# Two residual layers: spectral mixing, four-direction row scan, expert feed-forward

A Trainium2 kernel in raw Bass, and a series of changes to it. Each change is traced through the code, then its result is given.

The kernel normalises its input, mixes it through a two-dimensional spectrum, adds a residual, runs a top-8 expert layer, normalises again, scans a banded convolution over the rows in four directions, and runs a second expert layer. SBUF is cut into the fixed regions `RA`, `RB`, `RCD` and `RE`, which successive phases reuse under different views, and `PS` holds the eight PSUM banks. PE does the transposes and matmuls, ACT and DVE drain PSUM and do the pointwise work, Pool squares, archives rows and adds convolution output, and SP and Pool issue the data moves, apart from one table load that ACT issues. In the scan, ACT seeds a bank with the bias, PE accumulates three banded products onto it, DVE adds the rectified sum to the source row in a four-slot `state`, and another engine archives that row. Every order between engines is an explicit semaphore count, so each wait must be at least the number of increments made by the work it needs, and a number that is reached.

## The inputs

The reference program's inputs, by name, type and shape:

~~~text
x: float32 [8, 32, 64, 64]
L0_conv_w1_real: float32 [32, 32, 32, 32]
L0_conv_w1_imag: float32 [32, 32, 32, 32]
L0_conv_w2_real: float32 [32, 32, 32, 32]
L0_conv_w2_imag: float32 [32, 32, 32, 32]
L0_ffn_gate_w: float32 [16, 32]
L0_ffn_gate_b: float32 [16]
L0_ffn_weight1: float32 [16, 33, 128]
L0_ffn_weight2: float32 [16, 129, 32]
L1_conv_w_d: float32 [32, 32, 9]
L1_conv_b_d: float32 [32]
L1_conv_w_u: float32 [32, 32, 9]
L1_conv_b_u: float32 [32]
L1_conv_w_r: float32 [32, 32, 9]
L1_conv_b_r: float32 [32]
L1_conv_w_l: float32 [32, 32, 9]
L1_conv_b_l: float32 [32]
L1_ffn_gate_w: float32 [16, 32]
L1_ffn_gate_b: float32 [16]
L1_ffn_weight1: float32 [16, 33, 128]
L1_ffn_weight2: float32 [16, 129, 32]
~~~

## The kernel

This version passes the check below. Parts that the changes do not touch are left out, as marked.

~~~python
from contextlib import ExitStack
import numpy as np
import concourse.bass as bass
from concourse import mybir
B, C, H, W = 8, 32, 64, 64
P = 128
BL, BH = P // C, B * C // P
TOK = H * W
KY = W // 2
NE, NHID = 16, 128
Q = 4
HO = H // Q
TAPS = 9
NT = TOK // P
BANK = 512
NW = 4
WRUN = W // NW
MO = P // 2
CHAINS = ((0, 4), (4, 8))
OC = P // 2
SEEDS = ((0, 1), (1, 2))
KYC = 4
NCH = KY // KYC
X8 = H // 2 // Q
WCOLS = 2 * X8 * KYC * 2 * C
NF = BH * TOK
LN_C_EPS, LN_T_EPS = (1e-6, 1e-6), 1e-5
MASKED = -3.0e38
F32 = mybir.dt.float32
BF16 = mybir.dt.bfloat16
ALU = mybir.AluOpType
ACT = mybir.ActivationFunctionType
AX_X = mybir.AxisListType.X
def build_kernel(nc, x_in, dft, wspec, conv_w, conv_b, gate_w, gate_b, w1, w2, b2, own, out):
    with ExitStack() as ctx:
        def sb(name, shape, dt=F32):
            return ctx.enter_context(nc.sbuf_tensor(name, shape, dt))
        def sem(name):
            return ctx.enter_context(nc.semaphore(name))
        RA, RB, RCD = sb("RA", [P, NF]), sb("RB", [P, NF]), sb("RCD", [P, 2 * NF])
        RC, RD = RCD[:, 0:NF], RCD[:, NF:2 * NF]
        RE = sb("RE", [P, 3 * WCOLS])
        PS = ctx.enter_context(nc.psum_tensor("PS", [P, 8, BANK], F32))
# ... lines 44 to 72 left out
        s_xc, s_sqp = sem("centred_copied"), sem("squared_pool")
        s_std, s_rec, s_nrm = sem("std_ready"), sem("rstd_ready"), sem("ln_normed")
        s_full, s_da, s_dd = sem("group_full"), sem("group_drained_act"), sem("group_drained_dve")
        s_f2, s_xba, s_xbd = sem("spectrum_full"), sem("xb_written_act"), sem("xb_written_dve")
        s_mix, s_ma, s_md = sem("mixed"), sem("mix_drained_act"), sem("mix_drained_dve")
        s_t0, s_t1 = sem("products_re_turned"), sem("products_im_turned")
        s_tmp, s_comb = sem("products_im_copied"), sem("products_combined")
        s_tf, s_td = sem("turned_full"), sem("turned_drained")
        s_df, s_dr = sem("dft_h_full"), sem("dft_h_drained")
        s_if1, s_res = sem("image_full"), sem("residual_added")
        s_pr, s_lg = sem("projected"), sem("logits_scaled")
        s_ld, s_pm = sem("logits_drained"), sem("top8_of_quarter")
        s_mx, s_nm, s_rep = sem("top8_found"), sem("negmax_ready"), sem("top8_replaced")
        s_exp, s_rs, s_msk = sem("exps_ready"), sem("rsum_ready"), sem("weights_masked")
        s_ord = sem("weights_ordered")
        s_wt, s_wtd = sem("weights_turned"), sem("weights_scaled")
        s_rt, s_rr = sem("rsum_turned"), sem("rsum_row_copied")
        s_rb, s_rp = sem("rsum_spread"), sem("rsum_rep_copied")
        s_pl, s_pc = sem("pooled_full"), sem("pooled_copied")
        s_h, s_g = sem("hidden_full"), sem("gelu_done")
# ... lines 93 to 104 left out
        N_SET, N_PAR = 5, 7
        def blk(region, n):
            return region[:, n * P:(n + 1) * P]
        def banks(b0, nb):
            return PS[:, b0:b0 + nb, :].rearrange("p k c -> p (k c)")
        XB = RB[:, :].rearrange("p (s x z r q b) -> p s x z r q b", s=2, x=X8, z=2 * KYC, r=2, q=Q)
        Z = RCD[:, :].rearrange("p (c x w n) -> p c x w n", c=NCH, x=X8, w=2)
        V = RA[:, :].rearrange("p (c x a r n) -> p c x a r n", c=NCH, x=X8, a=2, r=2)
        V_of_b = RA[:, :].rearrange("p (c m b) -> p c m b", c=NCH, b=B)
        WR = RE[:, :].rearrange("p (s a x y n) -> p s a x y n", s=3, a=2, x=X8, y=KYC)
        imtmp = RE[:, 0:2 * 1024].rearrange("p (s n) -> p s n", s=2)
        square = RE[:, 2 * WCOLS:3 * WCOLS].rearrange("p (s n) -> p s n", s=2)
        LT = RD[:, 0:TOK].rearrange("p (t h n) -> p t h n", h=BH, t=NT)
        L = (RB[:, 0:TOK], RC[:, 0:TOK])
        L2, E = RD[:, 0:TOK], RD[:, TOK:2 * TOK]
        WTOK = RE[:, 0:WCOLS].rearrange("p (t n) -> p t n", t=NT)
        XW = RD.rearrange("p (i b o v) -> p i b o v", i=Q, b=B, o=HO)
        XV = RE[:, 0:NF].rearrange("p (j b o v) -> p j b o v", j=Q, b=B, o=HO)
        XF = RB[:, :].rearrange("p (v j b o) -> p (v j) b o", v=HO, j=Q, b=B)
        CO = RD.rearrange("p (k i w t o) -> p k i w t o", k=NW, i=Q, w=WRUN, t=BH)
        X3 = RA[:, :].rearrange("p (k t i w o) -> p k t i w o", k=NW, t=BH, i=Q, w=WRUN)
        state = RE[:, 2 * WCOLS + 3072:2 * WCOLS + 3072 + 4 * B * (HO + 2)].rearrange(
            "p (s b v) -> p s b v", s=4, b=B)
        def by_run(ap, k):
            return ap.rearrange("p (o i w) -> p i w o", o=HO, i=Q)[:, :, W - WRUN * (k + 1):W - WRUN * k, :]
        G_T1 = 0
        G_LT = (8, 12)
        LN0, EX0 = (0, 16), (8, 24)
        POOL_GROUPS = (1, 3, 5)
        LNS, EXS = (0, 13), (8, 21)
        def slot(j):
            return banks(2 * (j % 4), 2)
        def wait_drained(eng, j):
            eng.wait_ge(s_da, j // 2 + 1)
            if j >= 1:
                eng.wait_ge(s_dd, (j + 1) // 2)
        def wait_one_drained(eng, j):
            eng.wait_ge(s_dd if j % 2 else s_da, j // 2 + 1)
        def turn_slot(g):
            return banks(2 * (g % 2), 2)
        def dft_slot(g):
            return banks(4 + 2 * (g % 2), 2)
        def f1_pairs(g, i):
            o = RC.rearrange("p (t k r h) -> p t h r k", t=BH, k=KY, r=2)[:, g // 4, 16 * (g % 4):16 * (g % 4) + 16]
            return [(o, i.rearrange("p (h r k) -> p h r k", r=2, k=KY))]
        def t1_pairs(j):
            g = j - G_T1
            return [(RA[:, 1024 * g:1024 * g + 1024], slot(j))]
        def xb_pairs(c, first):
            pairs = []
            for bl in (first, first + 1):
                for q in range(Q):
                    i = PS[C * bl:C * bl + C, 2 * (c % 2):2 * (c % 2) + 2, :].rearrange(
                        "p h (z q r x) -> p q h z r x", q=Q, r=2, x=X8)
                    o = XB[C * q:C * q + C, c % 2, :, :, :, q].rearrange("p x z r (h b) -> p b h z r x", h=BH)
                    pairs.append((o[:, bl], i[:, q]))
            return pairs
        def z_bank(c, k):
            return RCD[:, 2048 * c + BANK * k:2048 * c + BANK * (k + 1)]
        def t2_pairs(c):
            pairs = []
            for bh in range(BH):
                o = RB[:, :].rearrange("p (t k b o) -> p t b k o", t=BH, k=KY, b=BL)[:, bh, :, KYC * c:KYC * c + KYC]
                i = turn_slot(c)[:, BANK * bh:BANK * (bh + 1)].rearrange("p (b y o) -> p b y o", b=BL, y=KYC)
                pairs.append((o, i))
            return pairs
        def if2_pairs(g):
            o = RD.rearrange("p (t h r k) -> p t k r h", t=BH, h=H, r=2)[:, g % 2, 8 * (g // 2):8 * (g // 2) + 8]
            return [(o, dft_slot(g).rearrange("p (k r h) -> p k r h", k=8, r=2))]
        def t3_pairs(g):
            return [(RB[:, 1024 * g:1024 * g + 1024], turn_slot(g))]
        def xw_pairs(g, i):
            i = i.rearrange("p (b o i v) -> p i b o v", b=BL, o=4, i=Q)
            return [(XW[:, k, :, 4 * (g % 4):4 * (g % 4) + 4, :].rearrange("p (b t) o v -> p t b o v", t=BH)[:, g // 4],
                     i[:, k]) for k in range(Q)]
        FED = (5, 9)
        def ln_slot(g):
            return banks(2 * (g % 4), 2)
        def lt_pair(l, j):
            g = j - G_LT[l]
            if l == 0:
                return L[0][:, 1024 * g:1024 * g + 1024], slot(j)
            return by_run(L[1], g), slot(j).rearrange("p (i w o) -> p i w o", i=Q, w=WRUN)
        def part(x, l, g):
            if l == 0:
                return x[:, 1024 * g:1024 * g + 1024]
            return x.rearrange("p (h w) -> p h w", w=W)[:, :, W - WRUN * (g + 1):W - WRUN * g]
        CW = (E, RC[:, TOK:2 * TOK])
        def centred(l, g):
            return RB[:, 1024 * (7 - g):1024 * (8 - g)] if l else RA[:, 1024 * g:1024 * g + 1024]
        def row_count(s, t):
            return 127 * (s // 2) + 63 * (s % 2) + t + 1
        def state_count(s, t, c):
            return len(CHAINS) * (row_count(s, t) - 1) + c + 1
        def seed_of(c):
            return next(i for i, (c0, c1) in enumerate(SEEDS) if c0 <= c < c1)
        def state_slot(s, u):
            return (u + 3 * (s % 2)) % 4
        def conv_bank(s, u, c):
            b0, b1 = CHAINS[c]
            c0, c1 = SEEDS[seed_of(c)]
            bank = 2 * c0 + (s + u + 1) % 2 * (c1 - c0) + c - c0
            return PS[:, bank, 0:(b1 - b0) * HO].rearrange("p (b v) -> p b v", v=HO)
        def archive_row(eng, s, q, u):
            eng.wait_ge(s_st, state_count(s, Q * q + u, len(CHAINS) - 1))
            return row_at(DST[s], s, q, u), state[:, state_slot(s, u), :, 1:1 + HO]
        def row_at(image, s, q, u):
            if s % 2:
                q, u = HO - 1 - q, Q - 1 - u
            if image is XF:
                return XF[:, Q * q + u]
            if image is XW:
                return XW[:, u, :, q, :]
            return XV[:, u, :, :, q]
        SRC, DST = (XW, XW, XV, XF), (XW, XW, XF, XF)
        MOVED = (5, 5, 4, 2)
        def on_pool(n, m):
            return m == 3 or (m == 2 and n % 2 == 0)
        def wait_columns(eng, j):
            share = sum(on_pool(j, i) for i in range(Q))
            eng.wait_ge(s_ph[j], 16 * (Q * len(MOVED) - share))
            eng.wait_ge(s_php[j], 16 * share)
        def move_rows(eng, n, mine, sems):
            o1 = HO - sum(MOVED[:n])
            o0 = o1 - MOVED[n]
            eng.wait_ge(s_arc, 63 + 63 - Q * o0)
            for j in range(Q):
                for i in range(Q):
                    if mine(j, i):
                        eng.dma_start(XV[C * i:C * i + C, j, :, o0:o1, :],
                                      XW[C * j:C * j + C, i, :, o0:o1, :]).then_inc(sems[j], 16)
        def move_columns(eng, v0, v1, mine, done):
            k = NW - 1 - v0 // (HO // NW)
            w0 = Q * v0 % WRUN
            eng.wait_ge(s_arl, 63 - Q * v0)
            for i in range(Q):
                for bl in range(BL):
                    if mine(i, bl):
                        eng.dma_start(CO[C * bl:C * bl + C, k, i, w0:w0 + Q * (v1 - v0)],
                                      XF[C * i:C * i + C, Q * v0:Q * v1, BH * bl:BH * bl + BH, :]
                                      ).then_inc(done, 16)
        def add_conv(eng, k, bh, done):
            eng.tensor_tensor(X3[:, k, bh], CO[:, k, :, :, bh], by_run(RC[:, TOK * bh:TOK * (bh + 1)], k),
                              ALU.add).then_inc(done, 1)
        block = ctx.enter_context(nc.Block())
        @block.sync
        def _(sp):
            for g in range(8):
                sp.dma_start(RA[:, 1024 * g:1024 * g + 1024], x_in[:, 1024 * g:1024 * g + 1024]).then_inc(s_x[g], 16)
            for c in range(2):
                sp.dma_start(RE[:, WCOLS * c:WCOLS * (c + 1)], wspec[c]).then_inc(s_wc[c], 16)
            for o, i in ((conv_sb, conv_w), (convb_sb, conv_b), (gate_sb, gate_w), (gateb_sb, gate_b),
                         (w2_sb, w2), (b2_sb, b2), (own_sb, own)):
                sp.dma_start(o[:], i).then_inc(s_par, 16)
            sp.dma_start(w1_sb[:], w1[0]).then_inc(s_w1[0], 16)
            for c in range(2, NCH):
                if c == 2:
                    sp.wait_ge(s_sum, 8)
                else:
                    sp.wait_ge(s_mix, 4 * (c - 2))
                sp.dma_start(RE[:, WCOLS * (c % 3):WCOLS * (c % 3 + 1)], wspec[c]).then_inc(s_wc[c % 3], 16)
            sp.wait_ge(s_t0, NCH)
            sp.wait_ge(s_t1, NCH)
            sp.dma_start(RC, x_in).then_inc(s_xr, 16)
            sp.wait_ge(s_h, 1)
            sp.dma_start(w1_sb[:], w1[1]).then_inc(s_w1[1], 16)
            for n in range(len(MOVED)):
                move_rows(sp, n, lambda j, i: n < len(MOVED) - 1 or not on_pool(j, i), s_ph)
            for k in range(3):
                move_columns(sp, 12 - 4 * k, 16 - 4 * k, lambda i, bl: True, s_co[k])
            move_columns(sp, 0, 4, lambda i, bl: not on_pool(i, bl), s_co[3])
            for i in range(2 * NW):
                halves = out.rearrange("p (k t a n) -> p k a t n", k=NW, t=BH, a=2)
                done = RA[:, :].rearrange("p (k t a n) -> p k a t n", k=NW, t=BH, a=2)
                sp.wait_ge(s_ad, 16 + 2 * (i + 1))
                sp.dma_start(halves[:, i // 2, i % 2], done[:, i // 2, i % 2]).then_inc(s_out, 16)
            sp.wait_ge(s_out, 16 * 2 * NW)
        @block.gpsimd
        def _(pool):
            pool.memset(RB[:, :], 0.0).then_inc(s_zero, 1)
            def squares(l):
                for g in POOL_GROUPS:
                    pool.wait_ge(s_xc, 8 * l + g + 1)
                    pool.wait_ge(s_sum, EX0[l] + g - 1)
                    xc = centred(l, g)
                    pool.tensor_tensor(square[:, 1, 0:1024], xc, xc, ALU.mult).then_inc(s_sqp, 1)
            squares(0)
            pool.memset(state, 0.0).then_inc(s_pad, 1)
            def archive(s, q, u):
                o, i = archive_row(pool, s, q, u)
                pool.tensor_copy(o, i).then_inc(s_arc, 1)
            for s in range(3):
                if s == 2:
                    move_rows(pool, len(MOVED) - 1, on_pool, s_php)
                    wait_columns(pool, 0)
                    pool.tensor_copy(XF[:, 0], XV[:, 0, :, :, 0])
                for r in range(1, H):
                    archive(s, r // Q, r % Q)
            for k in range(NW - 2):
                pool.wait_ge(s_co[k], 16 * Q * BL)
                for bh in range(BH):
                    add_conv(pool, k, bh, s_x3)
            move_columns(pool, 0, 4, on_pool, s_cop)
            squares(1)
        @block.tensor
        def _(pe):
            def group(j, ins, rhs):
                for n, lhs in enumerate(ins):
                    if rhs is None:
                        m = pe.transpose(blk(slot(j), n), lhs, ident)
                    else:
                        m = pe.matmul(blk(slot(j), n), lhs, rhs, start=True, stop=True)
                m.then_inc(s_full, 1)
            def centre_group(ln, g):
                if ln == 0:
                    pe.wait_ge(s_x[g], 16)
                else:
                    pe.wait_ge(s_ad, 2 * g + 2 if g < 2 else 16)
                if g >= 4:
                    pe.wait_ge(s_fd, 8 * ln + g - 3)
# ... lines 325 to 332 left out
            def norm_tokens(ln, follow):
                def follower(g):
                    pe.wait_ge(s_nrm, 8 * ln + g + 1)
                    follow(g).then_inc(s_ff, 1)
                if ln == 1:
                    follower(0)
                for g in range(2 * ln, 4):
                    centre_group(ln, g)
                for g in range(ln, 8):
                    follower(g)
                    if 1 <= g < 5:
                        centre_group(ln, g + 3)
            def keep_warm(bank, n):
                for _ in range(n):
                    pe.matmul(PS[:, bank, 0:P], warm[:, :], warm[:, :], start=True, stop=True)
# ... lines 348 to 350 left out
            def dft_w(g):
                for n in range(8):
                    m = pe.matmul(blk(ln_slot(g), n), blk(RD, 8 * g + n), fwd_w, start=True, stop=True)
                return m
# ... lines 355 to 379 left out
            def mix(c):
# ... lines 381 to 383 left out
                for k in range(4):
                    if c >= 1:
                        pe.wait_ge(s_md if k < 2 else s_ma, 2 * (c - 1) + k % 2 + 1)
                    for n in range(8):
                        x, y = divmod(8 * k + n, KYC)
# ... lines 389 to 401 left out
            for c in range(NCH):
                if c == 0:
                    pe.wait_ge(s_xbd, NCH)
                    pe.wait_ge(s_xba, NCH)
                pe.wait_ge(s_md, 2 * NCH if c else 2)
                pe.wait_ge(s_ma, 2 * NCH if c else 2)
                for w, full, read in ((1, s_t1, s_tmp), (0, s_t0, s_comb)):
                    if c >= 2:
# ... lines 410 to 414 left out
            def turn(g, ins):
                for n, lhs in enumerate(ins):
                    m = pe.transpose(blk(turn_slot(g), n), lhs, ident)
                m.then_inc(s_tf, 1)
            def turn_spectrum(c):
                pe.wait_ge(s_comb, max(c + 1, NCH - 1))
                if c >= 2:
                    pe.wait_ge(s_td, c - 1)
                turn(c, [V_of_b[:, c, :, b] for b in range(B)])
            def dft_h(g):
                pe.wait_ge(s_td, 2 * (g // 2) + 2)
                if g >= 2:
                    pe.wait_ge(s_dr, g - 1)
                for n in range(8):
                    m = pe.matmul(blk(dft_slot(g), n), blk(RB, KY * (g % 2) + 8 * (g // 2) + n), inv_h,
                                  start=True, stop=True)
                m.then_inc(s_df, 1)
# ... lines 432 to 440 left out
            def turn_image(g):
                if g == 0:
                    pe.wait_ge(s_dr, 7)
                if g == 4:
                    pe.wait_ge(s_dr, 8)
                pe.wait_ge(s_td, 8 + max(g - 1, 0))
                turn(g, [blk(RD, 8 * g + n) for n in range(8)])
            def dft_w_back(g):
                pe.wait_ge(s_td, 8 + g + 1)
                if g < 2:
                    pe.wait_ge(s_dr, 7 + g)
                else:
                    pe.wait_ge(s_res, g - 1)
                for n in range(8):
                    m = pe.matmul(blk(dft_slot(g), n), blk(RB, 8 * g + n), inv_w, start=True, stop=True)
                m.then_inc(s_if1, 1)
# ... lines 457 to 462 left out
            def experts(l):
                if l == 0:
                    pe.wait_ge(s_gpc, 2)
                    pe.wait_ge(s_res, 6)
                    keep_warm(0, 16)
                    pe.wait_ge(s_res, 8)
                if l == 1:
                    pe.wait_ge(s_st, state_count(3, H - 1, len(CHAINS) - 1))
                for g in range(8):
                    if l == 1:
                        if g < 4:
                            pe.wait_ge(s_x3, 2 * (g // 2) + 2)
                        else:
                            pe.wait_ge(s_x3d, g - 3)
                    if g >= 2:
                        pe.wait_ge(s_xc, 8 * l + g - 1)
                    for n in range(8):
                        t, bh = 8 * (g // 2) + n, g % 2
                        src = blk(RC, bh * NT + t) if l == 0 else blk(RA, 8 * g + n)
                        m = pe.matmul(PS[:, 4 * (g % 2) + n // 2, 192 * (n % 2):192 * (n % 2) + 192], src,
                                      proj[:, l, :], start=True, stop=True)
                    m.then_inc(s_pr, 1)
                for g in range(4):
                    pe.wait_ge(s_lg, 8 * l + 2 * g + 2)
                    if g % 2 == 0:
                        pe.wait_ge(s_xc, 8 * l + 7 + g // 2)
                    group(G_LT[l] + g, [LT[:, 8 * g + n].rearrange("p h n -> p (h n)") for n in range(8)], None)
                pe.wait_ge(s_ld, 4 * l + 4)
                keep_warm(0, 110)
                pe.wait_ge(s_rs, l + 1)
                pe.transpose(PS[0:1, 6, 0:P], rsum[:, :], ident).then_inc(s_rt, 1)
                def pool_tokens(g):
                    pe.wait_ge(s_wtd, 4 * l + g + 1)
                    for t in range(8 * g, 8 * g + 8):
                        for bh in range(BH):
                            xc = blk(centred(l, 2 * (t // 8) + bh), t % 8)
                            for a in range(2):
                                own_rows = slice(MO * a, MO * (a + 1))
                                own_cols = slice(MO * bh + 2 * NE * a, MO * bh + 2 * NE * (a + 1))
                                m = pe.matmul(PS[own_rows, 4 + bh, own_cols], xc[:, own_rows], WTOK[:, t, own_cols],
                                              start=(t == 0), stop=(t == NT - 1))
                    return m
                for g in range(4):
                    pe.wait_ge(s_ord if l else s_msk, g + 1)
                    if g >= 2:
                        pe.wait_ge(s_wtd, 4 * l + g - 1)
                    for n in range(8):
                        m = pe.transpose(blk(banks(2 * (g % 2), 2), n), blk(CW[l], 8 * g + n), ident)
                    m.then_inc(s_wt, 1)
                    if g < 2:
                        keep_warm(7, 14)
                    if g == 1 + 2 * l:
                        pe.wait_ge(s_rr, l + 1)
                        pe.matmul(PS[0:C, 7, 0:P], ones[:, :], rs_row[:, :], start=True, stop=True).then_inc(s_rb, 1)
                    if g >= 1:
                        pool_tokens(g - 1)
                pool_tokens(3).then_inc(s_pl, 1)
                keep_warm(3, 16)
                pe.wait_ge(s_pc, l + 1)
                pe.wait_ge(s_w1[l], 16)
                for e in range(NE):
                    for a in range(2):
                        units = slice(MO * a, MO * (a + 1))
# ... lines 526 to 539 left out
                for k in range(16):
# ... lines 541 to 547 left out
                    pe.matmul(PS[:, 4 + k % 4, :], espread[:, BL * bh:BL * bh + BL, :].rearrange("p b o -> p (b o)"), rhs,
                              start=True, stop=True).then_inc(s_sc, 1)
                    if l == 0 and k in FED:
                        centre_group(1, FED.index(k))
            experts(0)
            def turn_rows(g):
                for n in range(8):
                    bl, hb = divmod(n, 2)
                    m = pe.transpose(blk(ln_slot(g), n), blk(RA, 8 * g + BL * hb + bl), ident)
                return m
            norm_tokens(1, turn_rows)
            pe.wait_ge(s_fd, 16)
            pe.wait_ge(s_pad, 1)
            for bank in range(2 * len(CHAINS)):
                m = pe.matmul(PS[:, bank, 0:P], warm[:, :], warm[:, :], start=True, stop=True)
            m.then_inc(s_bits, 1)
            for s in range(4):
                def step(q, u):
                    for c, (b0, b1) in enumerate(CHAINS):
                        pe.wait_ge(s_st, state_count(s, Q * q + u - 1, c))
                        if c == SEEDS[seed_of(c)][0]:
                            pe.wait_ge(s_seed, len(SEEDS) * (63 * s + Q * q + u - 1) + seed_of(c) + 1)
                        for d in range(3):
                            prev = state[:, state_slot(s, u - 1), b0:b1, d:d + HO]
                            for o in range(0, P, OC):
                                m = pe.matmul(conv_bank(s, u, c)[o:o + OC], conv_sb[:, s, d, o:o + OC], prev,
                                              start=False, stop=(d == 2), skip_group_check=True)
                        m.then_inc(s_cv, 1)
                for r in range(1, H):
                    step(r // Q, r % Q)
            experts(1)
        @block.scalar
        def _(act):
            act.dma_start(dft_sb[:], dft).then_inc(s_dft, 16)
            def root(n, first, width, eps):
                act.wait_ge(s_sum, n + 1)
                act.activation(std[:, first:first + width], sums[:, first:first + width], ACT.Sqrt, bias=eps,
                               scale=1.0 / C).then_inc(s_std, 1)
            def norm_tokens(ln, pairs):
                def drain_follower(g):
                    act.wait_ge(s_ff, 8 * ln + g + 1)
                    for o, i in pairs(g, ln_slot(g)):
                        m = act.copy(o, i)
                    m.then_inc(s_fd, 1)
                for g in range(8):
# ... lines 593 to 597 left out
                    if LN0[ln] + g >= 2:
                        act.wait_ge(s_sum, LN0[ln] + g - 1)
                    act.activation(square[:, g % 2, 0:1024], ln_slot(g), ACT.Square).then_inc(s_sq, 1)
                    if ln == 1 and g < 2:
                        root(LN0[1] + g, 32 * g, 32, eps_sb[:, 0:1])
# ... lines 603 to 607 left out
            def drain(j, pairs):
                act.wait_ge(s_full, j + 1)
                for o, i in pairs(j):
                    m = act.copy(o, i)
                m.then_inc(s_da, 1)
# ... lines 613 to 616 left out
            def spread(c):
                act.wait_ge(s_f2, c + 1)
                if c == 0:
                    act.wait_ge(s_zero, 1)
                if c >= 2:
                    act.wait_ge(s_mix, 4 * (c - 1))
                for o, i in xb_pairs(c, 2):
                    m = act.copy(o, i)
                m.then_inc(s_xba, 1)
            spread(0)
            for c in range(NCH):
                if c + 1 < NCH:
                    spread(c + 1)
                for k in (2, 3):
                    act.wait_ge(s_mix, 4 * c + k + 1)
                    act.copy(z_bank(c, k), PS[:, 4 + k, :]).then_inc(s_ma, 1)
            for c in range(NCH):
                act.wait_ge(s_t1, c + 1)
                if c >= 2:
                    act.wait_ge(s_comb, c - 1)
                act.copy(imtmp[:, c % 2, :], banks(4 * (c % 2) + 2, 2)).then_inc(s_tmp, 1)
            for first, pairs in ((0, t2_pairs), (8, t3_pairs)):
                for g in range(8):
# ... lines 640 to 643 left out
            def experts(l):
                for g in range(8):
                    act.wait_ge(s_pr, 8 * l + g + 1)
                    xc = PS[:, 4 * (g % 2):4 * (g % 2) + 4, 0:384].rearrange("p k (j n) -> p k j n", j=2)[:, :, :, 0:P]
                    t0, bh = 8 * (g // 2), g % 2
                    raw = PS[:, 4 * (g % 2):4 * (g % 2) + 4, 0:384].rearrange("p k (j n) -> p k j n", j=2)[:, :, :, P:]
                    act.copy(LT[:, t0:t0 + 8, bh, :].rearrange("p (k j) n -> p k j n", j=2), raw)
                    if g not in POOL_GROUPS:
                        act.wait_ge(s_sum, EX0[l] + g - 1)
                        act.activation(square[:, g % 2, 0:1024].rearrange("p (k j n) -> p k j n", k=4, j=2), xc,
                                       ACT.Square).then_inc(s_sq, 1)
                    act.copy(centred(l, g).rearrange("p (k j n) -> p k j n", k=4, j=2), xc).then_inc(s_xc, 1)
                    if g >= 1:
                        root(EX0[l] + g - 1, 32 * (g - 1), 32, eps_sb[:, 1:2])
                root(EX0[l] + 7, 224, 32, eps_sb[:, 1:2])
                for j in range(G_LT[l], G_LT[l] + 4):
                    act.wait_ge(s_full, j + 1)
                    o, i = lt_pair(l, j)
                    act.activation(o, i, ACT.Identity, bias=gateb_sb[:, l:l + 1]).then_inc(s_ld, 1)
                act.wait_ge(s_nm, l + 1)
                act.activation(E, L[l], ACT.Exp, bias=negmax[:, :], accum_out=expsum[:, :]).then_inc(s_exp, 1)
                if l == 1:
                    for k in range(NW):
                        act.wait_ge(s_msk, 4 + k + 1)
                        act.copy(CW[1][:, 1024 * k:1024 * k + 1024].rearrange("p (i w o) -> p i w o", i=Q, w=WRUN),
                                 by_run(E, k)).then_inc(s_ord, 1)
                        if k == 0:
                            act.wait_ge(s_rt, l + 1)
                            act.copy(rs_row[:, :], PS[0:1, 6, 0:P]).then_inc(s_rr, 1)
                else:
                    act.wait_ge(s_rt, l + 1)
                    act.copy(rs_row[:, :], PS[0:1, 6, 0:P]).then_inc(s_rr, 1)
                act.wait_ge(s_rb, l + 1)
                act.copy(rs_rep[:, :], PS[0:C, 7, 0:P]).then_inc(s_rp, 1)
                act.wait_ge(s_h, l + 1)
                act.activation(hid[:, :, :].rearrange("p e b -> p (e b)"), PS[:, 6, 0:P], ACT.Gelu).then_inc(s_g, 1)
            act.wait_ge(s_par, 16 * N_PAR)
            experts(0)
            norm_tokens(1, xw_pairs)
            def seed(s, u, i):
                c0, c1 = SEEDS[i]
                n = (CHAINS[c0][1] - CHAINS[c0][0]) * HO
                first = 2 * c0 + (s + u + 1) % 2 * (c1 - c0)
                banks_of = PS[:, first:first + c1 - c0, 0:n]
                act.copy(banks_of, convb_sb[:, s:s + 1].unsqueeze(2).to_broadcast([P, c1 - c0, n])).then_inc(s_seed, 1)
            act.wait_ge(s_bits, 1)
            for u in (1, 2):
                for i in range(len(SEEDS)):
                    seed(0, u, i)
            for s in range(4):
                def step(q, u, after):
                    if after < 4:
                        for i, (c0, c1) in enumerate(SEEDS):
                            act.wait_ge(s_st, state_count(s, Q * q + u, c1 - 1))
                            seed(after, u if after == s else u - 1, i)
                    if s == 3:
                        o, i = archive_row(act, s, q, u)
                        act.copy(o, i).then_inc(s_arl, 1)
                for r in range(1, H):
                    step(r // Q, r % Q, s if r < H - 2 else s + 1)
            experts(1)
        @block.vector
        def _(dve):
# ... lines 707 to 711 left out
            def norm_tokens(ln):
                def total(g):
                    dve.wait_ge(s_sq, LNS[ln] + g + 1)
                    dve.tensor_reduce(sums[:, 32 * g:32 * g + 32],
                                      square[:, g % 2, 0:1024].rearrange("p (a c) -> p a c", c=C), AX_X,
                                      ALU.add).then_inc(s_sum, 1)
                def norm(g):
                    r = rstd[:, 32 * g:32 * g + 32]
                    dve.wait_ge(s_std, LN0[ln] + g + 1)
                    dve.reciprocal(r, std[:, 32 * g:32 * g + 32]).then_inc(s_rec, 1)
                    dve.wait_ge(s_rec, LN0[ln] + g + 1)
                    if ln == 0:
                        m = dve.tensor_tensor(RD[:, 1024 * g:1024 * g + 1024].rearrange("p (a c) -> p a c", c=C),
# ... lines 725 to 735 left out
                def add_experts(first, last):
                    for k in range(first, last):
                        x2 = RC[:, BANK * k:BANK * (k + 1)]
                        dve.wait_ge(s_sc, k + 1)
                        dve.tensor_tensor(x2, PS[:, 4 + k % 4, :], x2, ALU.add).then_inc(s_ad, 1)
# ... lines 741 to 763 left out
            def drain(j, pairs):
                dve.wait_ge(s_full, j + 1)
                for o, i in pairs(j):
                    m = dve.tensor_copy(o, i)
                m.then_inc(s_dd, 1)
            norm_tokens(0)
            dve.wait_ge(s_gp, 1)
            dve.tensor_copy(proj[:, :, P:], PS[:, 6:8, 0:BL * NE]).then_inc(s_gpc, 1)
            for j in range(G_T1 + 1, G_T1 + 8, 2):
                drain(j, t1_pairs)
            def spread(c):
                dve.wait_ge(s_f2, c + 1)
                if c == 0:
                    dve.wait_ge(s_zero, 1)
                if c >= 2:
                    dve.wait_ge(s_mix, 4 * (c - 1))
                for o, i in xb_pairs(c, 0):
                    m = dve.tensor_copy(o, i)
                m.then_inc(s_xbd, 1)
            spread(0)
            for c in range(NCH):
                if c + 1 < NCH:
                    spread(c + 1)
                for k in (0, 1):
                    dve.wait_ge(s_mix, 4 * c + k + 1)
                    dve.tensor_copy(z_bank(c, k), PS[:, 4 + k, :]).then_inc(s_md, 1)
            dve.tensor_copy(proj[:, :, 0:P], centre.unsqueeze(1).to_broadcast([P, 2, P])).then_inc(s_gpc, 1)
            for c in range(NCH):
                dve.wait_ge(s_t0, c + 1)
# ... lines 793 to 808 left out
            def experts(l):
                def total(g):
                    if g in POOL_GROUPS:
                        dve.wait_ge(s_sqp, 3 * l + g // 2 + 1)
                    else:
                        dve.wait_ge(s_sq, EXS[l] + (g + 1) // 2 + 1)
                    dve.tensor_reduce(sums[:, 32 * g:32 * g + 32],
                                      square[:, g % 2, 0:1024].rearrange("p (a c) -> p a c", c=C), AX_X,
                                      ALU.add).then_inc(s_sum, 1)
                def scale(g):
                    t0, bh = 8 * (g // 2), g % 2
                    r = rstd[:, :].rearrange("p (t h b) -> p h t b", h=BH, b=BL)[:, bh, t0:t0 + 8, :]
                    dve.wait_ge(s_std, EX0[l] + g + 1)
                    dve.reciprocal(r, std[:, 32 * g:32 * g + 32].rearrange("p (t b) -> p t b", b=BL)
                                   ).then_inc(s_rec, 1)
                    dve.wait_ge(s_rec, EX0[l] + g + 1)
                    lt = LT[:, t0:t0 + 8, bh, :].rearrange("p t (b e) -> p t b e", e=NE)
                    dve.tensor_tensor(lt, lt, r.unsqueeze(3).to_broadcast([P, 8, BL, NE]), ALU.mult).then_inc(s_lg, 1)
                if l == 1:
                    dve.wait_ge(s_co[NW - 2], 16 * Q * BL)
                    add_conv(dve, NW - 2, 0, s_x3d)
                    add_conv(dve, NW - 2, 1, s_x3d)
                total(0)
                for g in range(8):
                    if g < 7:
                        total(g + 1)
                    scale(g)
                    if l == 1 and g == 2:
                        share = sum(on_pool(i, bl) for i in range(Q) for bl in range(BL))
                        dve.wait_ge(s_cop, 16 * share)
                        dve.wait_ge(s_co[NW - 1], 16 * (Q * BL - share))
                        add_conv(dve, NW - 1, 0, s_x3d)
                        add_conv(dve, NW - 1, 1, s_x3d)
                for g in range(4):
                    dve.wait_ge(s_ld, 4 * l + g + 1)
                    dve.max(cand[:, 8 * g:8 * g + 8], part(L[l], l, g)).then_inc(s_pm, 1)
                dve.wait_ge(s_pm, 4 * l + 4)
                dve.max(top8[:, :], cand[:, :]).then_inc(s_mx, 1)
                dve.wait_ge(s_mx, l + 1)
                dve.tensor_scalar(negmax[:, :], top8[:, 0:1], -1.0, None, ALU.mult).then_inc(s_nm, 1)
                dve.match_replace(L2, top8[:, :], L[l], MASKED).then_inc(s_rep, 1)
                dve.wait_ge(s_exp, l + 1)
                dve.reciprocal(rsum[:, :], expsum[:, :]).then_inc(s_rs, 1)
                dve.wait_ge(s_rep, l + 1)
                def mask(g):
                    left, chosen = (part(x, l, g) for x in (L2, E))
                    dve.scalar_tensor_tensor(out=chosen, in0=left, scalar=MASKED / 2, in1=chosen,
                                             op0=ALU.is_le, op1=ALU.mult).then_inc(s_msk, 1)
                def weigh(g):
                    dve.wait_ge(s_wt, 4 * l + g + 1)
                    dve.tensor_tensor(WTOK[:, 8 * g:8 * g + 8, :].rearrange("p t (b e) -> p (t b) e", e=NE),
                                      banks(2 * (g % 2), 2).rearrange("p (a e) -> p a e", e=NE),
                                      rstd[:, 64 * g:64 * g + 64].unsqueeze(2).to_broadcast([P, 64, NE]),
                                      ALU.mult).then_inc(s_wtd, 1)
                mask(0)
                mask(1)
# ... lines 865 to 883 left out
                dve.tensor_tensor(eout[:, :, :].rearrange("p b e -> p e b"),
                                  PS[0:C, 7, 0:P].rearrange("p (e b) -> p e b", b=B),
                                  b2_sb[:, l, :].unsqueeze(2).to_broadcast([C, NE, B]), ALU.add).then_inc(s_ob, 1)
                dve.wait_ge(s_ot, l + 1)
                dve.scalar_tensor_tensor(out=espread[:, :, :],
                                         in0=PS[:, 4, 0:C].unsqueeze(1).to_broadcast([P, B, C]),
                                         scalar=rsum[:, :], in1=own_sb[:, :].unsqueeze(2).to_broadcast([P, B, C]),
                                         op0=ALU.mult, op1=ALU.mult).then_inc(s_os, 1)
                if l == 1:
                    for k in range(16):
# ... lines 894 to 899 left out
            for s in range(4):
                if s % 2 == 0:
                    if s == 0:
                        dve.wait_ge(s_pad, 1)
                        dve.wait_ge(s_fd, 16)
                    else:
                        wait_columns(dve, 0)
                    for b0, b1 in CHAINS:
                        dve.tensor_copy(state[:, 0, b0:b1, 1:1 + HO], row_at(SRC[s], s, 0, 0)[:, b0:b1, :]).then_inc(s_st, 1)
                else:
                    dve.wait_ge(s_arc, 63 * (s - 1) + 62)
                def step(q, u):
                    for c, (b0, b1) in enumerate(CHAINS):
                        r = Q * q + u
                        dve.wait_ge(s_cv, len(CHAINS) * (63 * s + r - 1) + c + 1)
                        if c == 0 and s == 3 and r > Q:
                            dve.wait_ge(s_arl, r - Q)
                        elif c == 0 and 63 * s + r > Q:
                            dve.wait_ge(s_arc, 63 * s + r - Q)
                        dve.scalar_tensor_tensor(out=state[:, state_slot(s, u), b0:b1, 1:1 + HO], in0=conv_bank(s, u, c),
                                                 scalar=0.0, in1=row_at(SRC[s], s, q, u)[:, b0:b1, :],
                                                 op0=ALU.max, op1=ALU.add).then_inc(s_st, 1)
                for r in range(1, H):
                    if s == 2 and r < Q:
                        wait_columns(dve, r)
                    step(r // Q, r % Q)
            experts(1)
def dft_tables():
# ... lines 928 to 945 left out
def banded(w):
    m = np.zeros((Q, C, 3, Q, C), w.dtype)
    for d in range(3):
        for i in range(Q):
            for j in range(Q):
                k = Q * (d - 1) + i - j + TAPS // 2
                if 0 <= k < TAPS:
                    m[i, :, d, j, :] = w[:, :, k].T
    return m.reshape(P, 3, P)
def kernel(**inputs):
# ... lines 956 to 962 left out
    conv_b = np.stack([np.tile(a[f"L1_conv_b_{s}"], Q) for s in "durl"], 1)
# ... lines 964 to 967 left out
    gate_b = np.stack([np.tile(a[f"L{l}_ffn_gate_b"], B) for l in range(2)], 1)
# ... lines 969 to 976 left out
    args = [nc.dram_tensor(k, v.shape, F32, kind="ExternalInput").ap() for k, v in arrays.items()]
    args.append(nc.dram_tensor("out", (P, NF), F32, kind="ExternalOutput").ap())
# ... lines 979 to 984 left out
~~~

## The check

Each version is built for the chip and then run in the instruction-level simulator with its race detector on. The run must end, and the outputs must be finite and agree with the reference within bounds. A version can fail by a data race (a PSUM bank conflict among them), a semaphore race, a deadlock, NaN or inf, wrong values, a read of memory that it has not written, or a refusal by the build. The simulator fills memory that was never written with NaN and refuses most reads of bytes that still belong to an earlier tile.

## Change 1, to the kernel above

This one passes the check and is taken as given; a later change starts from it.

~~~diff
--- before.py
+++ after.py
@@ -272,7 +272,8 @@
                 move_rows(sp, n, lambda j, i: n < len(MOVED) - 1 or not on_pool(j, i), s_ph)
             for k in range(3):
                 move_columns(sp, 12 - 4 * k, 16 - 4 * k, lambda i, bl: True, s_co[k])
-            move_columns(sp, 0, 4, lambda i, bl: not on_pool(i, bl), s_co[3])
+            move_columns(sp, 2, 4, lambda i, bl: True, s_co[3])
+            move_columns(sp, 0, 2, lambda i, bl: not on_pool(i, bl), s_co[3])
             for i in range(2 * NW):
                 halves = out.rearrange("p (k t a n) -> p k a t n", k=NW, t=BH, a=2)
                 done = RA[:, :].rearrange("p (k t a n) -> p k a t n", k=NW, t=BH, a=2)
@@ -300,11 +301,11 @@
                     pool.tensor_copy(XF[:, 0], XV[:, 0, :, :, 0])
                 for r in range(1, H):
                     archive(s, r // Q, r % Q)
-            for k in range(NW - 2):
+            for k in range(NW - 1):
                 pool.wait_ge(s_co[k], 16 * Q * BL)
                 for bh in range(BH):
                     add_conv(pool, k, bh, s_x3)
-            move_columns(pool, 0, 4, on_pool, s_cop)
+            move_columns(pool, 0, 2, on_pool, s_cop)
             squares(1)
         @block.tensor
         def _(pe):
@@ -470,10 +471,10 @@
                     pe.wait_ge(s_st, state_count(3, H - 1, len(CHAINS) - 1))
                 for g in range(8):
                     if l == 1:
-                        if g < 4:
+                        if g < 6:
                             pe.wait_ge(s_x3, 2 * (g // 2) + 2)
                         else:
-                            pe.wait_ge(s_x3d, g - 3)
+                            pe.wait_ge(s_x3d, g - 5)
                     if g >= 2:
                         pe.wait_ge(s_xc, 8 * l + g - 1)
                     for n in range(8):
@@ -511,7 +512,7 @@
                     m.then_inc(s_wt, 1)
                     if g < 2:
                         keep_warm(7, 14)
-                    if g == 1 + 2 * l:
+                    if g == 1:
                         pe.wait_ge(s_rr, l + 1)
                         pe.matmul(PS[0:C, 7, 0:P], ones[:, :], rs_row[:, :], start=True, stop=True).then_inc(s_rb, 1)
                     if g >= 1:
@@ -564,17 +565,20 @@
             for s in range(4):
                 def step(q, u):
                     for c, (b0, b1) in enumerate(CHAINS):
-                        pe.wait_ge(s_st, state_count(s, Q * q + u - 1, c))
                         if c == SEEDS[seed_of(c)][0]:
                             pe.wait_ge(s_seed, len(SEEDS) * (63 * s + Q * q + u - 1) + seed_of(c) + 1)
+                        pe.wait_ge(s_st, state_count(s, Q * q + u - 1, c))
                         for d in range(3):
                             prev = state[:, state_slot(s, u - 1), b0:b1, d:d + HO]
                             for o in range(0, P, OC):
                                 m = pe.matmul(conv_bank(s, u, c)[o:o + OC], conv_sb[:, s, d, o:o + OC], prev,
                                               start=False, stop=(d == 2), skip_group_check=True)
                         m.then_inc(s_cv, 1)
-                for r in range(1, H):
-                    step(r // Q, r % Q)
+                for u in range(1, Q):
+                    step(0, u)
+                with pe.Fori(1, HO) as q:
+                    for u in range(Q):
+                        step(q, u)
             experts(1)
         @block.scalar
         def _(act):
@@ -667,12 +671,8 @@
                         act.wait_ge(s_msk, 4 + k + 1)
                         act.copy(CW[1][:, 1024 * k:1024 * k + 1024].rearrange("p (i w o) -> p i w o", i=Q, w=WRUN),
                                  by_run(E, k)).then_inc(s_ord, 1)
-                        if k == 0:
-                            act.wait_ge(s_rt, l + 1)
-                            act.copy(rs_row[:, :], PS[0:1, 6, 0:P]).then_inc(s_rr, 1)
-                else:
-                    act.wait_ge(s_rt, l + 1)
-                    act.copy(rs_row[:, :], PS[0:1, 6, 0:P]).then_inc(s_rr, 1)
+                act.wait_ge(s_rt, l + 1)
+                act.copy(rs_row[:, :], PS[0:1, 6, 0:P]).then_inc(s_rr, 1)
                 act.wait_ge(s_rb, l + 1)
                 act.copy(rs_rep[:, :], PS[0:C, 7, 0:P]).then_inc(s_rp, 1)
                 act.wait_ge(s_h, l + 1)
@@ -824,20 +824,17 @@
                     dve.wait_ge(s_rec, EX0[l] + g + 1)
                     lt = LT[:, t0:t0 + 8, bh, :].rearrange("p t (b e) -> p t b e", e=NE)
                     dve.tensor_tensor(lt, lt, r.unsqueeze(3).to_broadcast([P, 8, BL, NE]), ALU.mult).then_inc(s_lg, 1)
+                total(0)
                 if l == 1:
-                    dve.wait_ge(s_co[NW - 2], 16 * Q * BL)
-                    add_conv(dve, NW - 2, 0, s_x3d)
-                    add_conv(dve, NW - 2, 1, s_x3d)
-                total(0)
+                    share = sum(on_pool(i, bl) for i in range(Q) for bl in range(BL))
+                    dve.wait_ge(s_cop, 16 * share)
+                    dve.wait_ge(s_co[NW - 1], 16 * (2 * Q * BL - share))
+                    add_conv(dve, NW - 1, 0, s_x3d)
                 for g in range(8):
                     if g < 7:
                         total(g + 1)
                     scale(g)
-                    if l == 1 and g == 2:
-                        share = sum(on_pool(i, bl) for i in range(Q) for bl in range(BL))
-                        dve.wait_ge(s_cop, 16 * share)
-                        dve.wait_ge(s_co[NW - 1], 16 * (Q * BL - share))
-                        add_conv(dve, NW - 1, 0, s_x3d)
+                    if l == 1 and g == 1:
                         add_conv(dve, NW - 1, 1, s_x3d)
                 for g in range(4):
                     dve.wait_ge(s_ld, 4 * l + g + 1)
@@ -909,13 +906,13 @@
                 else:
                     dve.wait_ge(s_arc, 63 * (s - 1) + 62)
                 def step(q, u):
+                    r = Q * q + u
+                    if s == 3 and r > Q:
+                        dve.wait_ge(s_arl, r - Q)
+                    elif 63 * s + r > Q:
+                        dve.wait_ge(s_arc, 63 * s + r - Q)
                     for c, (b0, b1) in enumerate(CHAINS):
-                        r = Q * q + u
-                        dve.wait_ge(s_cv, len(CHAINS) * (63 * s + r - 1) + c + 1)
-                        if c == 0 and s == 3 and r > Q:
-                            dve.wait_ge(s_arl, r - Q)
-                        elif c == 0 and 63 * s + r > Q:
-                            dve.wait_ge(s_arc, 63 * s + r - Q)
+                        dve.wait_ge(s_cv, len(CHAINS) * (63 * s + Q * q + u - 1) + c + 1)
                         dve.scalar_tensor_tensor(out=state[:, state_slot(s, u), b0:b1, 1:1 + HO], in0=conv_bank(s, u, c),
                                                  scalar=0.0, in1=row_at(SRC[s], s, q, u)[:, b0:b1, :],
                                                  op0=ALU.max, op1=ALU.add).then_inc(s_st, 1)
~~~

## Change 2, on top of change 1

~~~diff
--- before.py
+++ after.py
@@ -16,9 +16,9 @@
 NW = 4
 WRUN = W // NW
 MO = P // 2
-CHAINS = ((0, 4), (4, 8))
-OC = P // 2
-SEEDS = ((0, 1), (1, 2))
+CHAINS = ((0, 3), (3, 6), (6, 8))
+OC = P // 4
+SEEDS = ((0, 2), (2, 3))
 KYC = 4
 NCH = KY // KYC
 X8 = H // 2 // Q
~~~

The change cuts the scan's batch into three chains instead of two, seeds the first two together, and halves each conv matmul's output slice to 32 partitions. Two things are to be checked: whether every conv_bank is seeded and has its written bits set before its first accumulating matmul, and whether the s_st, s_seed and s_cv counts agree across engines for three chains and two seed groups.

By the parity of `s + u + 1`, `conv_bank` gives chains 0 and 1 banks 0 and 1 or 2 and 3, and chain 2 bank 4 or 5. The loop `for bank in range(2 * len(CHAINS)):` now writes columns 0 to 127 of banks 0 to 5, and its last matmul increments `s_bits`; the Trainium skill's TensorE page has matmuls finish in program order. ACT awaits `s_bits`, then `seed` fills two banks of 48 columns or one of 32, matching widths 3, 3 and 2 times `HO`. Conv matmuls use `start=False` and four 32-partition slices, so no bit is cleared and all 128 partitions accumulate onto the bias.

DVE adds three to `s_st` per row in chain order, as `state_count` assumes. ACT reseeds a group after chain `c1 - 1`, DVE's last read of its banks. `s_seed` starts with 4 and gains 2 in each of 250 steps, giving 504; step n, from 0, awaits 2n + 1 at chain 0 and 2n + 2 at chain 2. PE adds three to `s_cv` in each of 252 steps, the factor DVE's wait uses. All counts agree.

Verdict: it passes the check.

Result: the version passed the check.

## Change 3, to the kernel above

~~~diff
--- before.py
+++ after.py
@@ -80,7 +80,7 @@
         s_tf, s_td = sem("turned_full"), sem("turned_drained")
         s_df, s_dr = sem("dft_h_full"), sem("dft_h_drained")
         s_if1, s_res = sem("image_full"), sem("residual_added")
-        s_pr, s_lg = sem("projected"), sem("logits_scaled")
+        s_pr, s_lg, s_lgd = sem("projected"), sem("logits_scaled_pool"), sem("logits_scaled_dve")
         s_ld, s_pm = sem("logits_drained"), sem("top8_of_quarter")
         s_mx, s_nm, s_rep = sem("top8_found"), sem("negmax_ready"), sem("top8_replaced")
         s_exp, s_rs, s_msk = sem("exps_ready"), sem("rsum_ready"), sem("weights_masked")
@@ -190,6 +190,10 @@
                 return x[:, 1024 * g:1024 * g + 1024]
             return x.rearrange("p (h w) -> p h w", w=W)[:, :, W - WRUN * (g + 1):W - WRUN * g]
         CW = (E, RC[:, TOK:2 * TOK])
+        def logits(g):
+            return LT[:, 8 * (g // 2):8 * (g // 2) + 8, g % 2, :].rearrange("p t (b e) -> p t b e", e=NE)
+        def rstd_of(g):
+            return rstd[:, :].rearrange("p (t h b) -> p h t b", h=BH, b=BL)[:, g % 2, 8 * (g // 2):8 * (g // 2) + 8, :]
         def centred(l, g):
             return RB[:, 1024 * (7 - g):1024 * (8 - g)] if l else RA[:, 1024 * g:1024 * g + 1024]
         def row_count(s, t):
@@ -282,13 +286,19 @@
         @block.gpsimd
         def _(pool):
             pool.memset(RB[:, :], 0.0).then_inc(s_zero, 1)
-            def squares(l):
-                for g in POOL_GROUPS:
-                    pool.wait_ge(s_xc, 8 * l + g + 1)
-                    pool.wait_ge(s_sum, EX0[l] + g - 1)
-                    xc = centred(l, g)
-                    pool.tensor_tensor(square[:, 1, 0:1024], xc, xc, ALU.mult).then_inc(s_sqp, 1)
-            squares(0)
+            def gate_groups(l):
+                for g in range(7):
+                    if g in POOL_GROUPS:
+                        pool.wait_ge(s_xc, 8 * l + g + 1)
+                        pool.wait_ge(s_sum, EX0[l] + g - 1)
+                        xc = centred(l, g)
+                        pool.tensor_tensor(square[:, 1, 0:1024], xc, xc, ALU.mult).then_inc(s_sqp, 1)
+                    if g >= 1:
+                        pool.wait_ge(s_rec, EX0[l] + g)
+                        pool.tensor_tensor(logits(g - 1), logits(g - 1),
+                                           rstd_of(g - 1).unsqueeze(3).to_broadcast([P, 8, BL, NE]),
+                                           ALU.mult).then_inc(s_lg, 1)
+            gate_groups(0)
             pool.memset(state, 0.0).then_inc(s_pad, 1)
             def archive(s, q, u):
                 o, i = archive_row(pool, s, q, u)
@@ -305,7 +315,7 @@
                 for bh in range(BH):
                     add_conv(pool, k, bh, s_x3)
             move_columns(pool, 0, 4, on_pool, s_cop)
-            squares(1)
+            gate_groups(1)
         @block.tensor
         def _(pe):
             def group(j, ins, rhs):
@@ -483,7 +493,10 @@
                                       proj[:, l, :], start=True, stop=True)
                     m.then_inc(s_pr, 1)
                 for g in range(4):
-                    pe.wait_ge(s_lg, 8 * l + 2 * g + 2)
+                    if g < 3:
+                        pe.wait_ge(s_lg, 6 * l + 2 * g + 2)
+                    else:
+                        pe.wait_ge(s_lgd, 2 * l + 2)
                     if g % 2 == 0:
                         pe.wait_ge(s_xc, 8 * l + 7 + g // 2)
                     group(G_LT[l] + g, [LT[:, 8 * g + n].rearrange("p h n -> p (h n)") for n in range(8)], None)
@@ -816,14 +829,13 @@
                                       square[:, g % 2, 0:1024].rearrange("p (a c) -> p a c", c=C), AX_X,
                                       ALU.add).then_inc(s_sum, 1)
                 def scale(g):
-                    t0, bh = 8 * (g // 2), g % 2
-                    r = rstd[:, :].rearrange("p (t h b) -> p h t b", h=BH, b=BL)[:, bh, t0:t0 + 8, :]
                     dve.wait_ge(s_std, EX0[l] + g + 1)
-                    dve.reciprocal(r, std[:, 32 * g:32 * g + 32].rearrange("p (t b) -> p t b", b=BL)
+                    dve.reciprocal(rstd_of(g), std[:, 32 * g:32 * g + 32].rearrange("p (t b) -> p t b", b=BL)
                                    ).then_inc(s_rec, 1)
-                    dve.wait_ge(s_rec, EX0[l] + g + 1)
-                    lt = LT[:, t0:t0 + 8, bh, :].rearrange("p t (b e) -> p t b e", e=NE)
-                    dve.tensor_tensor(lt, lt, r.unsqueeze(3).to_broadcast([P, 8, BL, NE]), ALU.mult).then_inc(s_lg, 1)
+                    if g >= 6:
+                        dve.wait_ge(s_rec, EX0[l] + g + 1)
+                        dve.tensor_tensor(logits(g), logits(g), rstd_of(g).unsqueeze(3).to_broadcast([P, 8, BL, NE]),
+                                          ALU.mult).then_inc(s_lgd, 1)
                 if l == 1:
                     dve.wait_ge(s_co[NW - 2], 16 * Q * BL)
                     add_conv(dve, NW - 2, 0, s_x3d)
~~~

The change moves the logit scaling of groups 0 to 5 from DVE to Pool, interleaved with the squares in gate_groups, and counts DVE's remaining two groups on s_lgd. Two things are to be checked: whether Pool's s_rec wait orders each logits multiply after the writes of its LT and rstd operands, and whether PE's s_lg and s_lgd thresholds cover both groups of each LT block it transposes.

For each group ACT copies `raw` into `LT` and later calls `root` for it, which increments `s_std`. DVE's reciprocal of group g - 1 awaits that count, writes `rstd_of(g - 1)` and brings `s_rec` to `EX0[l] + g`, the value Pool awaits before multiplying `logits(g - 1)`. The Trainium skill's PSUM page calls ScalarE's queue strict FIFO, so the `LT` copy lies behind that `s_std`, and both operands are written. The wait closes no circle: `total(3)` needs the square of group 3, which Pool issues after the multiply of group 1, and DVE passes `scale(1)` before `total(3)`. Likewise `scale(3)` precedes `total(5)`.

PE's block g transposes `LT[:, 8 * g + n]` with both halves, which are groups 2g and 2g + 1. Pool adds six to `s_lg` per layer, in group order, and `6 * l + 2 * g + 2` asks for 2, 4 and 6 of them. Block 3 holds groups 6 and 7; DVE scales each after its own `s_rec` wait and adds two to `s_lgd`, as `2 * l + 2` requires. Every block is covered.

Verdict: it passes the check.

Result: the version passed the check.

## Change 4, on top of change 3

~~~diff
--- before.py
+++ after.py
@@ -298,6 +298,12 @@
                         pool.tensor_tensor(logits(g - 1), logits(g - 1),
                                            rstd_of(g - 1).unsqueeze(3).to_broadcast([P, 8, BL, NE]),
                                            ALU.mult).then_inc(s_lg, 1)
+                    if g not in POOL_GROUPS:
+                        continue
+                    pool.wait_ge(s_xc, 8 * l + g + 1)
+                    pool.wait_ge(s_sum, EX0[l] + g - 1)
+                    xc = centred(l, g)
+                    pool.tensor_tensor(square[:, 1, 0:1024], xc, xc, ALU.mult).then_inc(s_sqp, 1)
             gate_groups(0)
             pool.memset(state, 0.0).then_inc(s_pad, 1)
             def archive(s, q, u):
@@ -836,10 +842,6 @@
                         dve.wait_ge(s_rec, EX0[l] + g + 1)
                         dve.tensor_tensor(logits(g), logits(g), rstd_of(g).unsqueeze(3).to_broadcast([P, 8, BL, NE]),
                                           ALU.mult).then_inc(s_lgd, 1)
-                if l == 1:
-                    dve.wait_ge(s_co[NW - 2], 16 * Q * BL)
-                    add_conv(dve, NW - 2, 0, s_x3d)
-                    add_conv(dve, NW - 2, 1, s_x3d)
                 total(0)
                 for g in range(8):
                     if g < 7:
~~~

The change adds a second square block for POOL_GROUPS at the end of each gate_groups pass and removes DVE's s_co[NW - 2] wait and its two add_conv calls on quarter NW - 2. Two things are to be checked: whether s_x3d reaches every count PE awaits in experts(1), and whether each s_sqp count that total awaits stands for the finished square of its own group.

In `experts(1)` PE awaits `s_x3d` at 1 to 4 for g from 4 to 7. The removed calls leave only the two `add_conv` calls at `g == 2`, so the count ends at 2 and g = 6 never passes. ACT then lacks `s_pr`, and DVE's `total(6)` lacks its `s_sq`: a deadlock, but in the second layer. `gate_groups(0)` runs long before.

There, at g = 1, Pool squares into `square[:, 1, 0:1024]`, multiplies `logits(0)` and squares into the same columns again, taking `s_sqp` to 1 and then 2. At g = 3 the first square writes those columns after `s_sum` reaches 10. That is `total(1)`, which awaited only `s_sqp` 1. The `s_rec` wait at g = 2 rests on `scale(1)`, and that on `total(2)`, which awaits `s_sq`. Nothing orders the repeated square of group 1 before the write of group 3: a data race.

On a chip each Pool core rewrites its own partitions in order, so that pair alone is harmless. But `total(3)` awaits `s_sqp` 2, already supplied by group 1's repeat, and can sum the wrong group.

Verdict: it fails with a data race.

Result: the version failed with a data race.

~~~text
RaceCondition: Single-core race (core 0)
WRITE(RE) without proper synchronization with prior op WRITE(RE) which is Pool instruction #9, but this WRITE is only synchronized with Pool instructions through #7.
Prior Instruction I-238 :  PL TensorTensor wait:S[summed]>=8 out=[dt.float32@RE_set+10240:[[12288, 128], [1, 1024]]] in=[dt.float32@RA_set+1024:[[8192, 128], [1, 1024]], dt.float32@RA_set+1024:[[8192, 128], [1, 1024]]] op=AluOpType.mult  update:S[squared_pool]++1
Current Instruction I-243 :  PL TensorTensor wait:S[summed]>=10 out=[dt.float32@RE_set+10240:[[12288, 128], [1, 1024]]] in=[dt.float32@RA_set+3072:[[8192, 128], [1, 1024]], dt.float32@RA_set+3072:[[8192, 128], [1, 1024]]] op=AluOpType.mult  update:S[squared_pool]++1
~~~
